# A change to a kernel

A Trainium2 kernel in raw Bass. Each change is traced through the code before it is run; then its result is given, and at the end why.

## The inputs

From the reference program:

~~~python
kernel_name = 'mk_adaln_ffn_d1_seqx_r4_3c47a5'
_drawn_inputs = setup_inputs
def setup_inputs(seed: int=0):
    np.random.seed(seed)
    _w = jnp.asarray
    def _rec_inputs():
        import jax
        import jax.numpy as jnp
        _rk = jax.random.key(seed)
        x = -7.109e-05 + 0.9999 * jax.random.normal(jax.random.fold_in(_rk, 1), (64, 64, 1024), jnp.float32)
        _lenS = 64 - jax.random.randint(jax.random.fold_in(_rk, 7), (64,), 0, max(1, 64 // 4) + 1, jnp.int32)
        _lenS2 = 64 - jax.random.randint(jax.random.fold_in(_rk, 8), (64,), 0, max(1, 64 // 4) + 1, jnp.int32)
        itok_B_0_15 = jax.random.randint(jax.random.fold_in(_rk, 11), (64,), 0, 16, jnp.int32)
        return (x, itok_B_0_15)
    x, itok_B_0_15 = _rec_inputs()
    def _L0_cond_setup():
        import jax, jax.numpy as jnp
        import numpy as np
        NUM_CONDITIONS = 16
        IN_CH = 64
        OUT_CH = 64
        B = 64
        T = 1024
        key = jax.random.key(seed)
        k_x, k_w, k_c = jax.random.split(key, 3)
        x = jax.random.normal(k_x, (B, IN_CH, T), dtype=jnp.float32)
        bound = float(np.sqrt(6.0 / IN_CH))
        weights = jax.random.uniform(k_w, (NUM_CONDITIONS, IN_CH, OUT_CH), dtype=jnp.float32, minval=-bound, maxval=bound)
        condition = jax.random.randint(k_c, (B,), 0, NUM_CONDITIONS, dtype=jnp.int64)
        return {'x': x, 'weights': weights, 'condition': condition}
    _L0_cond_all = _L0_cond_setup()
    _L0_cond_in = {k: v for k, v in _L0_cond_all.items() if k in ('weights',)}
    del _L0_cond_all
    def _L0_ffn_setup():
        import jax, jax.numpy as jnp
        import numpy as np
        import math
        B, S, IN, OUT = (4, 512, 1024, 1024)
        E, R, K = (8, 64, 128)
        SCALE = 64.0 / 64.0
        MULTIPLIER = 1.0
        key = jax.random.key(seed)
        ks = jax.random.split(key, 6)
        return {'x': jax.random.normal(ks[0], (B, S, IN), jnp.float32), 'W_org': jax.random.normal(ks[1], (OUT, IN), jnp.float32) * 0.02, 'lora_down': jax.random.normal(ks[2], (E, IN, R), jnp.float32) * 0.02, 'lora_up': jax.random.normal(ks[3], (E, R, OUT), jnp.float32) * 0.02, 'lora_keys': jax.random.normal(ks[4], (E, K), jnp.float32), 'Wq': jax.random.normal(ks[5], (K, IN), jnp.float32) * 0.02}
    _L0_ffn_all = _L0_ffn_setup()
    _L0_ffn_in = {k: v for k, v in _L0_ffn_all.items() if k in ('W_org', 'lora_down', 'lora_up', 'lora_keys', 'Wq')}
    del _L0_ffn_all
    return {'x': x, 'itok_B_0_15': itok_B_0_15, 'L0_cond_weights': _L0_cond_in['weights'], 'L0_ffn_W_org': _L0_ffn_in['W_org'], 'L0_ffn_lora_down': _L0_ffn_in['lora_down'], 'L0_ffn_lora_up': _L0_ffn_in['lora_up'], 'L0_ffn_lora_keys': _L0_ffn_in['lora_keys'], 'L0_ffn_Wq': _L0_ffn_in['Wq']}
def setup_inputs(seed=0):
    import zlib
    import numpy as np
    out = dict(_drawn_inputs(seed))
    spreads = {}
    factors = {'L0_ffn_lora_keys': 8.0, 'L0_ffn_Wq': 8.0}
    for name, (base, spread) in spreads.items():
        noise = np.random.default_rng([zlib.crc32(name.encode()), seed]).standard_normal(out[name].shape)
        drawn = base * np.exp(spread * noise) if base else spread * noise
        out[name] = jnp.asarray(drawn.astype(out[name].dtype))
    for name, factor in factors.items():
        out[name] = (out[name] * factor).astype(out[name].dtype)
    return out
~~~

## The kernel

This version passes the check below. Parts that the changes do not touch are left out, as marked.

~~~python
from contextlib import ExitStack
import concourse.bass as bass
from concourse import mybir
P = 128
F32 = mybir.dt.float32
F32R = mybir.dt.float32r
I32 = mybir.dt.int32
ALU = mybir.AluOpType
ACT = mybir.ActivationFunctionType
AX = mybir.AxisListType
PASSES = ((0, 0), (1, 0), (0, 1))
P1, P2, P6, P7, P5, P3, P4 = range(7)
# ... lines 13 to 24 left out
):
    B, C, IN = x.shape
    NCOND = cond_w.shape[0]
    OUT = w_org.shape[0]
    E, _, R = lora_down.shape
    K = wq.shape[0]
    ER = E * R
    BT = P // C
    T = B // BT
    NQ = T // 4
    NP = T // 2
    KC = IN // P
    EC = ER // P
    OC = OUT // P
    N = 512
    BQ = 4 * BT
    DP = 4
# ... lines 42 to 47 left out
    down_v = lora_down.rearrange("(n a) (k p) r -> n p (a k) r", n=DP, k=KC)
# ... lines 49 to 53 left out
    with ExitStack() as ctx:
# ... lines 55 to 58 left out
        def sem(name):
            return ctx.enter_context(nc.semaphore(name))
        tu = [at(f"tu_{s}", 28672 * n, [P, NS, 2, N], F32R) for n, s in enumerate("hl")]
        down = [at(f"down_{s}", 57344 + 16384 * n, [P, KC, ER], F32R) for n, s in enumerate("hl")]
        yq = [at(f"yq_{s}", 90112 + 16384 * n, [P, KC, N], F32R) for n, s in enumerate("hl")]
        y_full = at("y_full", 122880, [P, 8, 4, P])
# ... lines 65 to 69 left out
        wq_raw = at("wq_raw", 172032, [P, IN])
# ... lines 71 to 94 left out
        ident = small("ident", [P, P])
        ones_r = small("ones_r", [P, P], F32R)
        gate = small("gate", [P, E, KC])
        keys_sb = small("keys_sb", [E, K])
        keys_t = small("keys_t", [K, E])
# ... lines 100 to 113 left out
        h_ps = psum("h_ps", [P, 2, N])
        x_ps = psum("x_ps", [P, 2, N])
        w_ps = psum("w_ps", [P, 2, N])
        keys_ps = h_ps[:, 0, 0:E]
        gate_ps = h_ps[:, 1, 128:128 + KC * E].rearrange("p (k e) -> p k e", e=E)
        scores = h_ps[:, 1, 0:2 * BQ * E]
        cond_loaded = sem("cond_loaded")
        keys_loaded = sem("keys_loaded")
        x_loaded = [sem(f"x_loaded_{i}") for i in range(4)]
        cw_loaded = [sem(f"cw_loaded_{i}") for i in range(4)]
        down_loaded = [sem(f"down_loaded_{n}") for n in range(DP)]
        wq_loaded = sem("wq_loaded")
        up_loaded = [sem(f"up_loaded_{n}") for n in range(EC)]
# ... lines 127 to 135 left out
        keys_turned = sem("keys_turned")
        keys_ready = sem("keys_ready")
        gate_done = sem("gate_done")
        gate_ready = sem("gate_ready")
        down_hi = sem("down_hi")
        down_lo = [sem(f"down_lo_{n}") for n in range(DP)]
# ... lines 142 to 144 left out
        tu_lo_pool = sem("tu_lo_pool")
        y_done = sem("y_done")
# ... lines 147 to 155 stand in the diff
        z_lo = sem("z_lo")
        scores_done = sem("scores_done")
        scores_ready = sem("scores_ready")
# ... lines 159 to 164 left out
        h_done = sem("h_done")
        g_ready = sem("g_ready")
# ... lines 167 to 172 left out
        r4_ready = sem("r4_ready")
        c11_ready = sem("c11_ready")
        c12_ready = sem("c12_ready")
# ... lines 176 to 200 left out
        def raw_piece(n):
            return down_raw[n][:, :].rearrange("p (a k r) -> p a k r", a=EP, k=KC)
# ... lines 203 to 232 left out
        def _(sp):
            def load_x(t):
                i = t % 4
                if t >= 4:
                    sp.wait_ge(y_done, 2 * (t - 3))
                sp.dma_start(x_sb[:, i, :], x_v[t, :, :]).then_inc(x_loaded[i], 16)
            def load_cw(t):
                i = t % 4
                if t >= 4:
                    sp.wait_ge(cw_ready, t - 3)
# ... lines 243 to 248 stand in the diff
                t, r = n // 2, n % 2
                sp.wait_ge(*copied(n))
                sp.dma_start(y_dram[t // 2, :, 4 * r:4 * r + 4, t % 2, :],
                             y_full[:, n % 8, :, :]).then_inc(y_stored[n % 8], 16)
            def store_r(j, b, ready):
                sp.wait_ge(ready, j + 1)
                sp.dma_start(r_dram[j, :, b, :], blk[j % 2][:, b, :]).then_inc(r_stored[j % 2], 16)
            def load_org(c):
                if c < 4:
                    sp.wait_ge(y_done, 2 * (T - 3 + c))
                else:
                    sp.wait_ge(org_turned, 2 * (c - 3))
                sp.dma_start(x_sb[:, c % 4, :], org_v[c]).then_inc(org_loaded[c % 4], 16)
            def load_yb(p):
                for n in range(4 * p, 4 * p + 4):
                    sp.wait_ge(y_stored[n % 8], 16 * (n // 8 + 1))
# ... lines 265 to 271 left out
            def load_xb(p, h):
                sp.dma_start(blkx[:, h, :, :].rearrange("p n s -> p (n s)"), x_rows[p, h]).then_inc(xb_loaded[h], 16)
            def store_out(p, b, added):
                sp.wait_ge(x_added, 4 * p + added)
                h, n = b // 2, b % 2
                sp.dma_start(out_rows[p, h][:, n * N:(n + 1) * N], blk[p % 3][:, b, :]).then_inc(out_stored[p % 3], 16)
            load_x(0)
            load_x(1)
            sp.wait_ge(cond_loaded, 16)
            sp.wait_ge(first_steps, 1)
            load_cw(0)
# ... lines 283 to 303 stand in the diff
                load_cw(t)
                load_x(t)
            for q in range(NQ):
                j0, j1 = 2 * q, 2 * q + 1
# ... lines 308 to 323 left out
                if q == NQ - 1:
                    for s in (P1, P2, P4):
                        sp.wait_ge(ga_hi[s], NP - 1)
                        sp.wait_ge(ga_lo[s], NP - 1)
                    for s in range(4):
                        sp.wait_ge(s_ready[s], NP - 1)
# ... lines 330 to 346 left out
            for p in range(NP):
                store_out(p, 0, 1)
                store_out(p, 3, 2)
                if p + 2 < NP:
                    if p == 0:
                        sp.wait_ge(tb_hi, 7)
                        sp.wait_ge(tb_lo, 7)
                    else:
                        sp.wait_ge(out_stored[(p - 1) % 3], 64 * ((p - 1) // 3 + 1))
                    load_r(p + 2)
                    for n in (P1, P2, P4):
                        sp.wait_ge(ba_hi[n], p + 1)
                        sp.wait_ge(ba_lo[n], p + 1)
                    for n in range(4):
                        sp.wait_ge(bs_ready[n], p + 1)
# ... lines 362 to 367 left out
                    load_xb(p + 1, 1)
            for i in range(3):
# ... lines 370 to 381 stand in the diff
                if t >= 3:
                    pool.wait_ge(y_done, 2 * (t - 2))
                pool.tensor_copy(cws[:, t % 3, :, :, :],
                                 cw_sb[:, i, :, :].rearrange("p b (d h) -> p b h d", h=2)).then_inc(cw_ready, 1)
            def split_up(n, hi):
                pool.wait_ge(tu_hi, hi)
                pool.tensor_tensor(tu[1][:, n, :, :], TU[n], tu[0][:, n, :, :], ALU.subtract).then_inc(tu_lo_pool, 1)
            def split_down(n):
                pool.wait_ge(down_loaded[n], 16)
                pool.wait_ge(down_hi, n + 1)
                pool.tensor_tensor(down_piece(1, n), raw_piece(n), down_piece(0, n),
                                   ALU.subtract).then_inc(down_lo[n], 1)
# ... lines 394 to 400 left out
            pool.memset(ident[:, :], 0.0).then_inc(first_steps, 1)
            pool.memset(ones_r[:, :].bitcast(F32), 1.0).then_inc(first_steps, 1)
            pool.wait_ge(first_steps, 2)
            pool.affine_select(out=ident[:, :], in_=ident[:, :], compare_op=ALU.not_equal, fill=1.0,
                               base=0, pattern=[[-1, P]], channel_multiplier=1).then_inc(first_steps, 1)
# ... lines 406 to 432 stand in the diff
                add_x(p, 1, o12_ready)
# ... lines 434 to 441 stand in the diff
                for b in range(BT):
                    which = act.value_load(cond_sb[0:1, BT * t + b:BT * t + b + 1], min_val=0, max_val=NCOND - 1)
                    act.dma_start(cw_sb[b * C:(b + 1) * C, t % 4, b, :], cond_w[which, :, :]).then_inc(cw_loaded[t % 4], 16)
            def copy_y(n):
# ... lines 446 to 453 stand in the diff
                t, r = n // 2, n % 2
# ... lines 455 to 462 stand in the diff
            def split_z(q):
                act.wait_ge(z_ready, q + 1)
                copy(zs[:, 0, :], z[:, :], z_hi)
            def exps(q):
                act.wait_ge(sdiff_ready, q + 1)
                nc.scalar.activation(sexp[:, :, :], sdiff[:, :, :], ACT.Exp,
                                     scale=1.0 / (C * float(K) ** 0.5)).then_inc(sexp_ready, 1)
            def hi_block(j, n, h, c):
                act.wait_ge(g_ready, EC * (j // 2) + 2 * c + 2)
                if j == 0 and n == P1:
                    act.wait_ge(down_lo[2], 1)
                    act.wait_ge(down_lo[3], 1)
# ... lines 475 to 477 left out
            def hi_sum(j, n, s):
                act.wait_ge(s_ready[s], j + 1)
                if j >= 1:
                    act.wait_ge(up_done[n], j)
                copy(g_slot(0, n), g_sum(s), ga_hi[n])
            def take_r(j, b, after, ready):
                act.wait_ge(up_done[after], j + 1)
                if j < 2:
                    act.wait_ge(tu_hi, 6 + j)
                    act.wait_ge(tu_lo, 4 + j)
                else:
                    act.wait_ge(r_stored[j % 2], 64 * (j // 2))
                copy(blk[j % 2][:, b, :], x_ps[:, j % 2, :], ready)
            def split_up(n, value):
                act.wait_ge(tu_sum, value)
                copy(tu[0][:, n, :, :], TU[n], tu_hi)
            def split_org(n):
                copy(tb[0][n][:, :, :], TBF[n], tb_hi)
# ... lines 496 to 503 stand in the diff
                if c < 4:
                    copy(org_f[0][0][:, :, c * P:(c + 1) * P], y_ps[:, 0, :].rearrange("p (k n) -> p k n", k=4), org_a)
                else:
                    act.wait_ge(org_turned, 2 * c + 2)
                    copy(org_f[1][1][:, :, (c - 4) * P:(c - 3) * P],
# ... lines 509 to 514 left out
            def b_hi_sum(p, n, s):
# ... lines 516 to 518 left out
                copy(b_slot(0, n), b_sum(s), ba_hi[n])
            act.dma_start(cond_sb[:, :], cond_v).then_inc(cond_loaded, 16)
            act.dma_start(keys_sb[:, :], lora_keys).then_inc(keys_loaded, 16)
            act.wait_ge(cond_loaded, 16)
# ... lines 523 to 554 stand in the diff
                else:
                    take_org(0)
                if q == 0:
                    for m in range(EC):
# ... lines 559 to 564 stand in the diff
                else:
                    take_org(1)
                hi_block(j0, P1, 0, 0)
                hi_sum(j0, P7, 2)
                if q == 0:
                    split_up(P3, 0)
                if more:
                    copy_y(n + 4)
                    copy_y(n + 5)
                else:
                    take_org(2)
# ... lines 576 to 584 stand in the diff
                hi_block(j0, P2, 0, 1)
                if more:
                    copy_y(n + 7)
# ... lines 588 to 638 stand in the diff
                take_r(j1, 3, P5, r4_ready)
                if more:
                    split_y(n + 7)
                else:
                    act.wait_ge(up_done[P7], NP)
                    b_hi_block(0, P1, 0, 0)
                take_r(j1, 1, P3, c12_ready)
            act.wait_ge(up_done[P4], NP)
# ... lines 647 to 670 left out
        def _(dve):
            def sub(dst, a, b, done):
                nc.vector.tensor_tensor(dst, a, b, ALU.subtract).then_inc(done, 1)
            def add(dst, a, b, done):
                nc.vector.tensor_tensor(dst, a, b, ALU.add).then_inc(done, 1)
            def copy_y(n):
                dve.wait_ge(y_done, n + 1)
                nc.vector.tensor_copy(y_full[:, n % 8, :, :],
                                      y_bank(n).rearrange("p (k n) -> p k n", k=4)).then_inc(y_copied_dve, 1)
# ... lines 680 to 693 stand in the diff
                sub(down_piece(1, n), raw_piece(n), down_piece(0, n), down_lo[n])
            def gate_sums(q):
                dve.wait_ge(y_summed, 8 * q + 8)
                nc.vector.tensor_tensor(yg[:, :, :, :],
                                        ysum[:, :, :].rearrange("p k b -> p b k").unsqueeze(2).to_broadcast([P, BQ, E, KC]),
                                        gate[:, :, :].unsqueeze(1).to_broadcast([P, BQ, E, KC]),
                                        ALU.mult).then_inc(yg_ready, 1)
                dve.wait_ge(yg_ready, q + 1)
                if q >= 1:
                    dve.wait_ge(z_hi, q)
                nc.vector.tensor_reduce(z[:, :].rearrange("p (b e) -> p b e", b=BQ), yg[:, :, :, :], AX.X,
                                        ALU.add).then_inc(z_ready, 1)
            def split_z(q):
                dve.wait_ge(z_ready, q + 1)
                dve.wait_ge(z_hi, q + 1)
                sub(zs[:, 1, :], z[:, :], zs[:, 0, :], z_lo)
            def softmax_first(q):
                dve.wait_ge(scores_done, q + 1)
                nc.vector.tensor_reduce(ssb[:, :, :].rearrange("p b e -> p (b e)"),
                                        scores.rearrange("p (h n) -> p n h", h=2), AX.X,
                                        ALU.add).then_inc(scores_ready, 1)
                dve.wait_ge(scores_ready, q + 1)
                nc.vector.tensor_reduce(smax[:, :], ssb[:, :, :], AX.X, ALU.max).then_inc(smax_ready, 1)
                dve.wait_ge(smax_ready, q + 1)
                nc.vector.tensor_tensor(sdiff[:, :, :], ssb[:, :, :],
                                        smax[:, :].unsqueeze(2).to_broadcast([P, BQ, E]),
                                        ALU.subtract).then_inc(sdiff_ready, 1)
            def softmax_last(q):
# ... lines 722 to 732 left out
            def scale_h(q, m):
                dve.wait_ge(coef_ready, 2 * q + 2)
                dve.wait_ge(h_done, EC * q + m + 1)
                if q == 0 and m == 0:
                    dve.wait_ge(down_lo[0], 1)
                    dve.wait_ge(down_lo[1], 1)
                if q >= 1:
                    for n in ((P1,), (P2, P4))[m // 2]:
                        dve.wait_ge(ga_hi[n], 2 * q)
                nc.vector.tensor_tensor(g32[:, :, m, :].rearrange("p w (b d) -> p w b d", d=C),
                                        h_ps[:, m % 2, :].rearrange("p (w b d) -> p w b d", w=2, d=C),
                                        coef[:, m, :].rearrange("p (w b) -> p w b", w=2).unsqueeze(3).to_broadcast(
                                            [P, 2, BQ // 2, C]),
                                        ALU.mult).then_inc(g_ready, 1)
            def sum_1(j):
                dve.wait_ge(g_ready, EC * (j // 2) + 4)
                if j >= 1:
                    dve.wait_ge(ga_hi[P5], j)
                    dve.wait_ge(ga_lo[P5], j)
# ... lines 752 to 759 left out
            def sum_3(j):
                dve.wait_ge(g_ready, EC * (j // 2) + 2)
                if j >= 1:
                    dve.wait_ge(ga_hi[P7], j)
                    dve.wait_ge(ga_lo[P7], j)
                sub(g_sum(2), g_block(j, 0, 0), g_block(j, 1, 0), s_ready[2])
            def sum_4(j):
                dve.wait_ge(s_ready[1], j + 1)
                if j >= 1:
                    dve.wait_ge(ga_hi[P3], j)
                    dve.wait_ge(ga_lo[P3], j)
                sub(g_sum(3), g_block(j, 0, 1), g_sum(1), s_ready[3])
            def lo_block(j, n, h, c):
                dve.wait_ge(ga_hi[n], j + 1)
                dve.wait_ge(g_ready, EC * (j // 2) + 2 * c + 2)
                sub(g_slot(1, n), g_block(j, h, c), g_slot(0, n), ga_lo[n])
            def lo_sum(j, n, s):
                dve.wait_ge(ga_hi[n], j + 1)
                dve.wait_ge(s_ready[s], j + 1)
                sub(g_slot(1, n), g_sum(s), g_slot(0, n), ga_lo[n])
            def end_c11(j):
                dve.wait_ge(up_done[P2], j + 1)
                dve.wait_ge(r1_ready, j + 1)
                add(blk[j % 2][:, 0, :], w_ps[:, 0, :], blk[j % 2][:, 0, :], c11_ready)
            def end_c22(j):
                dve.wait_ge(up_done[P7], j + 1)
                dve.wait_ge(r4_ready, j + 1)
                add(blk[j % 2][:, 3, :], w_ps[:, 1, :], blk[j % 2][:, 3, :], c22_ready)
            def end_c21(j):
                dve.wait_ge(up_done[P4], j + 1)
                dve.wait_ge(r2_ready, j + 1)
                add(blk[j % 2][:, 2, :], w_ps[:, 1, :], blk[j % 2][:, 2, :], c21_ready)
            def split_up(n, value):
                dve.wait_ge(tu_hi, value)
                sub(tu[1][:, n, :, :], TU[n], tu[0][:, n, :, :], tu_lo)
            def split_org(n, value):
                dve.wait_ge(tb_hi, value)
                sub(tb[1][n][:, :, :], TBF[n], tb[0][n][:, :, :], tb_lo)
# ... lines 798 to 804 stand in the diff
                                      y_ps[:, 1, :].rearrange("p (k n) -> p k n", k=4)).then_inc(org_b, 1)
            def sum_org(c):
                cols = slice((c - 4) * P, (c - 3) * P)
                dve.wait_ge(org_turned, 2 * c + 1)
                dve.wait_ge(tb_lo, 1)
                b12 = y_ps[:, 0, :].rearrange("p (k n) -> p k n", k=4)
                sub(org_f[0][0][:, :, cols], b12, org_f[0][0][:, :, cols], t1_part)
                dve.wait_ge(org_c, c - 3)
                sub(org_f[0][1][:, :, cols], org_f[1][1][:, :, cols], b12, t3_part)
            def b_sum_1(p):
                dve.wait_ge(yb_loaded[p % 2], 32 * (p // 2 + 1))
                if p >= 1:
                    dve.wait_ge(ba_hi[P5], p)
                    dve.wait_ge(ba_lo[P5], p)
# ... lines 819 to 833 left out
            def b_sum_4(p):
                dve.wait_ge(bs_ready[1], p + 1)
                if p >= 1:
                    dve.wait_ge(ba_hi[P3], p)
                    dve.wait_ge(ba_lo[P3], p)
# ... lines 839 to 855 left out
            def end_o22(p):
                dve.wait_ge(base_done[P7], p + 1)
                dve.wait_ge(b4_ready, p + 1)
                add(blk[p % 3][:, 3, :], w_ps[:, 1, :], blk[p % 3][:, 3, :], o22_ready)
            def end_o21(p):
# ... lines 861 to 916 stand in the diff
                else:
                    take_org(2)
                if q == 0:
# ... lines 920 to 925 stand in the diff
                sum_1(j0)
                sum_2(j0)
                lo_block(j0, P2, 0, 1)
# ... lines 929 to 938 stand in the diff
                    sub(U21, U21, U22, tu_sum)
# ... lines 940 to 984 stand in the diff
            end_c21(NP - 1)
            b_lo_block(0, P2, 0, 1)
            split_org(P3, 3)
# ... lines 988 to 1028 left out
        def _(pe):
            def make_y(n):
# ... lines 1031 to 1038 left out
                elif n >= 8:
                    pe.wait_ge(*copied(n - 2))
                for k in range(4):
                    col = (4 * r + k) * P
                    mm = nc.tensor.matmul(y_bank(n)[:, k * P:(k + 1) * P], x_sb[:, i, col:col + P],
# ... lines 1044 to 1074 stand in the diff
                pe.wait_ge(ga_hi[n], j + 1)
                pe.wait_ge(ga_lo[n], j + 1)
                if j == 0:
                    pe.wait_ge(tu_hi, built)
                    if n in (P2, P3):
# ... lines 1080 to 1082 left out
                for e in range(2):
                    for i, (s, w) in enumerate(PASSES):
                        mm = nc.tensor.matmul(bank, ga[s][:, n, e, :], tu[w][:, n, e, :],
                                              start=(first and e == 0 and i == 0), stop=(e == 1 and i == 2),
                                              skip_group_check=True)
                mm.then_inc(up_done[n], 1)
            def up_1(j):
                if j >= 2:
                    pe.wait_ge(c12_ready, j - 1)
# ... lines 1092 to 1112 left out
            def turn_org(c):
# ... lines 1114 to 1123 left out
                for a in range(2):
                    for k in range(4):
                        col = (4 * a + k) * P
                        mm = nc.tensor.transpose(y_ps[:, a, k * P:(k + 1) * P], x_sb[:, c % 4, col:col + P], ident[:, :])
                    mm.then_inc(org_turned, 1)
            def base_product(p, n, bank, first, built):
# ... lines 1130 to 1134 left out
                for k in range(4):
                    for i, (s, w) in enumerate(PASSES):
                        mm = nc.tensor.matmul(bank, ba[s][n][:, k, :], tb[w][n][:, k, :],
                                              start=(first and k == 0 and i == 0), stop=(k == 3 and i == 2),
                                              skip_group_check=True)
                mm.then_inc(base_done[n], 1)
            def base_1(p):
# ... lines 1142 to 1145 left out
                else:
                    pe.wait_ge(c12_ready, NP)
# ... lines 1148 to 1163 left out
            def base_5(p):
                pe.wait_ge(b2_ready, p + 1)
                base_product(p, P5, x_ps[:, p % 2, :], False, 6)
            def base_3(p):
                pe.wait_ge(b4_ready, p + 1)
                base_product(p, P3, x_ps[:, p % 2, :], False, 3)
            def base_4(p):
# ... lines 1171 to 1200 stand in the diff
                    turn_org(4)
                up_6(j0)
                up_7(j0)
                if not more:
                    turn_org(5)
                up_5(j0)
                up_1(j1)
                if not more:
                    turn_org(6)
                up_3(j0)
                up_4(j0)
# ... lines 1212 to 1219 stand in the diff
                up_3(j1)
                up_4(j1)
# ... lines 1222 to 1249 left out
~~~

## The check

Each version is built for the chip and then run in the instruction-level simulator with its race detector on. The run must end, and the outputs must be finite and agree with the reference within bounds. A version can fail by a data race, a semaphore race, a deadlock, NaN or inf, wrong values, a read of memory that it has not written, or a refusal by the build. The simulator fills memory that was never written with NaN and refuses most reads of bytes that still belong to an earlier tile.

## Change 1, to the kernel above

~~~diff
--- before.py
+++ after.py
@@ -147,9 +147,9 @@
         y_copied = sem("y_copied")
         y_copied_dve = sem("y_copied_dve")
         y_summed = sem("y_summed")
-        y_hi = sem("y_hi")
-        y_lo_dve = sem("y_lo_dve")
-        y_lo_pool = sem("y_lo_pool")
+        y_hi = [sem(f"y_hi_{r}") for r in range(2)]
+        y_lo = [sem(f"y_lo_{r}") for r in range(2)]
+        h_part = sem("h_part")
         yg_ready = sem("yg_ready")
         z_ready = sem("z_ready")
         z_hi = sem("z_hi")
@@ -243,6 +243,8 @@
                 for b in range(BT):
                     which = sp.value_load(cond_sb[0:1, BT * t + b:BT * t + b + 1], min_val=0, max_val=NCOND - 1)
                     sp.dma_start(cw_sb[b * C:(b + 1) * C, i, b, :], cond_w[which, :, :]).then_inc(cw_loaded[i], 16)
+            def load_down(n):
+                sp.dma_start(raw_piece(n).rearrange("p a k r -> p (a k) r"), down_v[n]).then_inc(down_loaded[n], 16)
             def load_up(n):
                 sp.dma_start(up_raw[:, n, :, :].rearrange("p h s -> p (h s)"), up_v[n]).then_inc(up_loaded[n], 16)
             def store_y(n):
@@ -283,21 +285,25 @@
             load_x(2)
             load_cw(2)
             load_x(3)
+            load_down(0)
+            load_down(1)
             sp.dma_start(wq_raw[:, :], wq).then_inc(wq_loaded, 16)
             load_cw(4)
             load_x(4)
+            load_down(2)
+            load_down(3)
             store_y(0)
             store_y(1)
+            load_cw(5)
+            load_x(5)
             load_up(0)
+            load_up(1)
             store_y(2)
             store_y(3)
-            load_up(1)
-            load_cw(5)
-            load_x(5)
+            load_up(2)
+            load_up(3)
             store_y(4)
             store_y(5)
-            load_up(2)
-            load_up(3)
             store_y(6)
             store_y(7)
             for t in (6, 7):
@@ -370,12 +376,10 @@
                 sp.wait_ge(out_stored[i], 64 * ((NP - 1 - i) // 3 + 1))
         @block.gpsimd
         def _(pool):
-            def split_y(n):
-                t = n // 2
-                i = t % 4
-                pool.wait_ge(y_hi, n + 1)
-                pool.tensor_tensor(yq[1][:, 4:8, i * P:(i + 1) * P], y_full[:, n % 8, :, :],
-                                   yq[0][:, 4:8, i * P:(i + 1) * P], ALU.subtract).then_inc(y_lo_pool, 1)
+            def split_y(t):
+                pool.wait_ge(y_hi[1], t + 1)
+                pool.tensor_tensor(yq[1][:, 4:8, t * P:(t + 1) * P], y_full[:, 2 * t + 1, :, :],
+                                   yq[0][:, 4:8, t * P:(t + 1) * P], ALU.subtract).then_inc(y_lo[1], 1)
             def turn_cw(t):
                 i = t % 4
                 pool.wait_ge(cw_loaded[i], 16 * BT * (t // 4 + 1))
@@ -406,27 +410,23 @@
             turn_cw(0)
             turn_cw(1)
             turn_cw(2)
-            split_y(1)
             turn_cw(3)
-            split_y(3)
             turn_cw(4)
-            split_y(5)
-            split_y(7)
+            split_down(1)
+            for t in range(4):
+                split_y(t)
             turn_cw(5)
-            split_down(1)
-            turn_cw(6)
             split_down(2)
             split_down(3)
             for q in range(NQ - 1):
                 if q == 0:
+                    turn_cw(6)
                     split_up(P2, 2)
                     turn_cw(7)
                     split_up(P3, 3)
                 else:
                     for m in range(4):
                         turn_cw(4 * (q + 1) + m)
-                for i in range(4):
-                    split_y(8 * (q + 1) + 2 * i + 1)
             for p in range(NP):
                 add_x(p, 0, o11_ready)
                 add_x(p, 3, o22_ready)
@@ -434,8 +434,6 @@
                 add_x(p, 2, o21_ready)
         @block.scalar
         def _(act):
-            def load_down(n):
-                act.dma_start(raw_piece(n).rearrange("p a k r -> p (a k) r"), down_v[n]).then_inc(down_loaded[n], 16)
             def copy(dst, src, done):
                 nc.scalar.activation(dst, src, ACT.Copy).then_inc(done, 1)
             def load_cw(t):
@@ -446,8 +444,8 @@
                 t, r = n // 2, n % 2
                 act.wait_ge(y_done, n + 1)
                 if n >= 8:
-                    act.wait_ge(y_summed, n - 7)
-                    act.wait_ge((y_lo_dve, y_lo_pool)[r], t - 3)
+                    act.wait_ge(y_summed, max(n - 7, 8))
+                    act.wait_ge(y_lo[r], t - 3)
                     act.wait_ge(y_stored[n % 8], 16 * (n // 8))
                 copy(y_full[:, n % 8, :, :], y_bank(n).rearrange("p (k n) -> p k n", k=4), y_copied)
             def split_y(n):
@@ -455,8 +453,8 @@
                 i = t % 4
                 act.wait_ge(*copied(n))
                 if n >= 8:
-                    act.wait_ge(h_done, EC * (n // 8))
-                copy(yq[0][:, 4 * r:4 * r + 4, i * P:(i + 1) * P], y_full[:, n % 8, :, :], y_hi)
+                    act.wait_ge(*((h_part, n // 8) if r == 0 else (h_done, EC * (n // 8))))
+                copy(yq[0][:, 4 * r:4 * r + 4, i * P:(i + 1) * P], y_full[:, n % 8, :, :], y_hi[r])
             def split_down(n):
                 act.wait_ge(down_loaded[n], 16)
                 copy(down_piece(0, n), raw_piece(n), down_hi)
@@ -496,8 +494,8 @@
             def take_org(c):
                 act.wait_ge(org_turned, 2 * c + 1)
                 if c == 0:
-                    act.wait_ge(y_lo_dve, T)
-                    act.wait_ge(y_lo_pool, T)
+                    act.wait_ge(y_lo[0], T)
+                    act.wait_ge(y_lo[1], T)
                     act.wait_ge(y_summed, 2 * T)
                     for n in range(8):
                         act.wait_ge(y_stored[n], 16 * NQ)
@@ -523,32 +521,25 @@
             act.wait_ge(first_steps, 1)
             load_cw(1)
             load_cw(3)
-            load_down(0)
-            load_down(1)
             copy_y(0)
             split_y(0)
-            split_y(1)
             copy_y(2)
             split_y(2)
-            split_y(3)
-            split_down(0)
             copy_y(4)
             split_y(4)
-            split_y(5)
-            load_down(2)
+            split_down(0)
             copy_y(6)
             split_y(6)
-            split_y(7)
-            load_down(3)
             split_down(1)
-            split_z(0)
+            for t in range(4):
+                split_y(2 * t + 1)
             split_down(2)
-            exps(0)
             split_down(3)
             for q in range(NQ):
                 j0, j1 = 2 * q, 2 * q + 1
                 n = 8 * (q + 1)
                 more = q < NQ - 1
+                split_z(q)
                 if more:
                     copy_y(n)
                     copy_y(n + 1)
@@ -559,6 +550,7 @@
                         act.wait_ge(up_loaded[m], 16)
                     split_up(P1, 0)
                     split_up(P2, 0)
+                exps(q)
                 if more:
                     copy_y(n + 2)
                     copy_y(n + 3)
@@ -576,9 +568,11 @@
                 if q == 0:
                     split_up(P6, 3)
                     split_up(P7, 3)
-                if q == 0:
                     split_up(P5, 3)
                 if more:
+                    split_y(n)
+                    split_y(n + 2)
+                    split_y(n + 4)
                     copy_y(n + 6)
                 else:
                     take_org(3)
@@ -588,51 +582,43 @@
                 hi_sum(j0, P6, 1)
                 hi_sum(j0, P5, 0)
                 take_r(j0, 0, P1, r1_ready)
-                hi_sum(j0, P3, 3)
-                if more:
-                    split_y(n)
+                if more:
+                    split_y(n + 6)
                     if q == 0:
                         split_up(P4, 4)
                 else:
                     act.wait_ge(org_a, 4)
                     split_org(P1)
                 hi_block(j1, P1, 0, 0)
+                hi_sum(j0, P3, 3)
                 take_r(j0, 2, P6, r2_ready)
                 hi_block(j0, P4, 1, 1)
-                if more:
-                    split_y(n + 1)
-                else:
+                if not more:
                     take_org(4)
+                take_r(j0, 3, P5, r4_ready)
                 hi_sum(j1, P6, 1)
-                take_r(j0, 3, P5, r4_ready)
-                if more:
-                    split_y(n + 2)
-                    split_z(q + 1)
-                else:
+                if not more:
                     take_org(5)
                 hi_block(j1, P2, 0, 1)
                 take_r(j1, 0, P1, r1_ready)
                 hi_sum(j1, P5, 0)
+                take_r(j0, 1, P3, c12_ready)
+                if more:
+                    split_y(n + 1)
+                hi_sum(j1, P7, 2)
                 if more:
                     split_y(n + 3)
-                take_r(j0, 1, P3, c12_ready)
-                hi_sum(j1, P7, 2)
-                if more:
-                    split_y(n + 4)
                 else:
                     take_org(6)
                     act.wait_ge(org_b, 4)
                     split_org(P2)
                 hi_sum(j1, P3, 3)
                 take_r(j1, 2, P6, r2_ready)
-                if more:
-                    split_y(n + 5)
-                else:
+                if not more:
                     take_org(7)
                 hi_block(j1, P4, 1, 1)
                 if more:
-                    split_y(n + 6)
-                    exps(q + 1)
+                    split_y(n + 5)
                 else:
                     act.wait_ge(org_c, 4)
                     split_org(P3)
@@ -680,14 +666,17 @@
             def sum_y(n):
                 t, r = n // 2, n % 2
                 dve.wait_ge(*copied(n))
+                if n >= 8:
+                    dve.wait_ge(yg_ready, n // 8)
                 nc.vector.tensor_reduce(ysum[:, 4 * r:4 * r + 4, BT * (t % 4):BT * (t % 4) + BT],
                                         y_full[:, n % 8, :, :].rearrange("p k (b d) -> p k b d", b=BT),
                                         AX.X, ALU.add).then_inc(y_summed, 1)
             def split_y(n):
-                i = (n // 2) % 4
-                dve.wait_ge(y_hi, n + 1)
-                sub(yq[1][:, 0:4, i * P:(i + 1) * P], y_full[:, n % 8, :, :],
-                    yq[0][:, 0:4, i * P:(i + 1) * P], y_lo_dve)
+                t, r = n // 2, n % 2
+                i = t % 4
+                dve.wait_ge(y_hi[r], t + 1)
+                sub(yq[1][:, 4 * r:4 * r + 4, i * P:(i + 1) * P], y_full[:, n % 8, :, :],
+                    yq[0][:, 4 * r:4 * r + 4, i * P:(i + 1) * P], y_lo[r])
             def split_down(n):
                 dve.wait_ge(down_loaded[n], 16)
                 dve.wait_ge(down_hi, n + 1)
@@ -798,7 +787,7 @@
             def take_org(c):
                 dve.wait_ge(org_turned, 2 * c + 2)
                 if c == 0:
-                    dve.wait_ge(y_lo_pool, T)
+                    dve.wait_ge(y_lo[1], T)
                     for n in range(8):
                         dve.wait_ge(y_stored[n], 16 * NQ)
                 nc.vector.tensor_copy(org_f[1][0][:, :, c * P:(c + 1) * P],
@@ -861,56 +850,57 @@
                 dve.wait_ge(base_done[P4], p + 1)
                 dve.wait_ge(b2_ready, p + 1)
                 add(blk[p % 3][:, 2, :], w_ps[:, 1, :], blk[p % 3][:, 2, :], o21_ready)
+            dve.wait_ge(keys_turned, 1)
+            nc.vector.tensor_copy(keys_t[:, :], keys_ps).then_inc(keys_ready, 1)
             for i in range(4):
                 copy_y(2 * i + 1)
                 split_y(2 * i)
-                if i == 1:
+                if i == 2:
                     split_down(0)
-                elif i < 3:
-                    sum_y(2 * i)
-            dve.wait_ge(keys_turned, 1)
-            nc.vector.tensor_copy(keys_t[:, :], keys_ps).then_inc(keys_ready, 1)
-            for n in (1, 2, 3, 5, 6, 7):
+            for n in range(8):
                 sum_y(n)
             dve.wait_ge(gate_done, 1)
             nc.vector.tensor_copy(gate[:, :, :].rearrange("p e k -> p k e"), gate_ps).then_inc(gate_ready, 1)
             dve.wait_ge(gate_ready, 1)
-            gate_sums(0)
-            split_z(0)
-            softmax_first(0)
-            softmax_last(0)
             for q in range(NQ):
                 j0, j1 = 2 * q, 2 * q + 1
                 n = 8 * (q + 1)
                 more = q < NQ - 1
                 if q > 0:
                     end_c21(j0 - 1)
-                scale_h(q, 0)
+                gate_sums(q)
+                if q > 0:
+                    split_y(n - 3)
+                    split_y(n - 1)
+                split_z(q)
                 if more:
                     sum_y(n)
                     sum_y(n + 1)
                 else:
                     take_org(0)
-                scale_h(q, 1)
-                sum_3(j0)
-                lo_block(j0, P1, 0, 0)
-                lo_sum(j0, P7, 2)
                 if q == 0:
                     split_up(P1, 1)
                     dve.wait_ge(tu_lo, 1)
                     sub(U11, U12, U11, tu_sum)
+                softmax_first(q)
+                softmax_last(q)
+                scale_h(q, 0)
+                scale_h(q, 1)
                 if more:
                     sum_y(n + 2)
                     sum_y(n + 3)
                 else:
                     take_org(1)
+                sum_3(j0)
+                lo_block(j0, P1, 0, 0)
+                lo_sum(j0, P7, 2)
+                sum_3(j1)
                 if q == 0:
                     dve.wait_ge(tu_sum, 1)
                     sub(U12, U22, U12, tu_sum)
                     dve.wait_ge(tu_lo_pool, 2)
                     dve.wait_ge(tu_sum, 2)
                     sub(U22, U22, U11, tu_sum)
-                scale_h(q, 2)
                 if more:
                     sum_y(n + 4)
                     sum_y(n + 5)
@@ -920,6 +910,11 @@
                     split_up(P6, 4)
                     split_up(P7, 5)
                     split_up(P5, 6)
+                if more:
+                    split_y(n)
+                    split_y(n + 2)
+                    split_y(n + 4)
+                scale_h(q, 2)
                 scale_h(q, 3)
                 if not more:
                     take_org(3)
@@ -929,10 +924,10 @@
                 lo_sum(j0, P6, 1)
                 sum_4(j0)
                 lo_sum(j0, P5, 0)
-                end_c11(j0)
                 if more:
                     sum_y(n + 6)
                     sum_y(n + 7)
+                end_c11(j0)
                 lo_sum(j0, P3, 3)
                 if q == 0:
                     dve.wait_ge(tu_sum, 3)
@@ -940,45 +935,35 @@
                     split_up(P4, 7)
                 lo_block(j1, P1, 0, 0)
                 if more:
-                    split_y(n)
+                    split_y(n + 6)
                 else:
                     split_org(P1, 1)
                 sum_1(j1)
                 sum_2(j1)
-                sum_3(j1)
                 lo_block(j0, P4, 1, 1)
-                if more:
-                    gate_sums(q + 1)
-                else:
+                end_c22(j0)
+                if not more:
                     sum_org(4)
-                end_c22(j0)
                 lo_sum(j1, P6, 1)
                 lo_block(j1, P2, 0, 1)
-                if more:
-                    split_z(q + 1)
-                else:
+                sum_4(j1)
+                if not more:
                     sum_org(5)
-                sum_4(j1)
+                end_c21(j0)
                 lo_sum(j1, P5, 0)
                 if more:
-                    split_y(n + 2)
-                end_c21(j0)
+                    split_y(n + 1)
                 lo_sum(j1, P7, 2)
+                if more:
+                    split_y(n + 3)
+                else:
+                    sum_org(6)
+                end_c11(j1)
+                lo_sum(j1, P3, 3)
+                lo_block(j1, P4, 1, 1)
                 if not more:
-                    sum_org(6)
-                lo_sum(j1, P3, 3)
-                if more:
-                    split_y(n + 4)
-                    softmax_first(q + 1)
-                end_c11(j1)
-                lo_block(j1, P4, 1, 1)
-                if more:
-                    split_y(n + 6)
-                else:
                     sum_org(7)
                 end_c22(j1)
-                if more:
-                    softmax_last(q + 1)
             split_org(P2, 2)
             dve.wait_ge(up_done[P7], NP)
             b_lo_block(0, P1, 0, 0)
@@ -1044,31 +1029,44 @@
                                           cws[:, t % 3, :, :, :].rearrange("p b h d -> p (b h d)"),
                                           start=True, stop=True)
                 mm.then_inc(y_done, 1)
-            def make_h(q, m):
-                if m == 1:
-                    pe.wait_ge(gate_ready, 1)
-                    pe.wait_ge(scores_ready, q + 1)
-                if EC * q + m >= 2:
-                    pe.wait_ge(g_ready, EC * q + m - 1)
-                if q == 0:
-                    pe.wait_ge(down_hi, m + 1)
-                    pe.wait_ge(down_lo[m], 1)
+            def make_h(q, a, r):
+                bank = (x_ps, h_ps)[a]
+                pe.wait_ge(y_hi[r], 4 * q + 4)
+                pe.wait_ge(y_lo[r], 4 * q + 4)
+                if r == 0:
+                    if a == 0:
+                        pe.wait_ge(c12_ready, 2 * q)
+                    else:
+                        pe.wait_ge(scores_ready, q + 1)
+                        pe.wait_ge(g_ready, EC * q)
+                for m in range(2):
+                    if q == 0 and r == 0:
+                        pe.wait_ge(down_hi, 2 * a + m + 1)
+                        pe.wait_ge(down_lo[2 * a + m], 1)
+                    col = (2 * a + m) * P
+                    for k in range(4 * r, 4 * r + 4):
+                        for i, (s, w) in enumerate(PASSES):
+                            mm = nc.tensor.matmul(bank[:, m, :], down[w][:, k, col:col + P], yq[s][:, k, :],
+                                                  start=(k == 0 and i == 0), stop=(k == KC - 1 and i == 2),
+                                                  skip_group_check=True)
+                    if r == 1:
+                        mm.then_inc(h_done, 1)
+                if a == 1 and r == 0:
+                    mm.then_inc(h_part, 1)
+            def make_gate():
+                pe.wait_ge(keys_ready, 1)
+                pe.wait_ge(wq_loaded, 16)
                 for k in range(KC):
-                    if m == 0 and k == 0:
-                        pe.wait_ge(y_hi, 8 * q + 7)
-                        pe.wait_ge(y_lo_dve, 4 * q + 4)
-                    if m == 0 and k == 4:
-                        pe.wait_ge(y_hi, 8 * q + 8)
-                        pe.wait_ge(y_lo_pool, 4 * q + 4)
-                    for i, (s, w) in enumerate(PASSES):
-                        mm = nc.tensor.matmul(h_ps[:, m % 2, :], down[w][:, k, m * P:(m + 1) * P], yq[s][:, k, :],
-                                              start=(k == 0 and i == 0), stop=(k == KC - 1 and i == 2))
-                mm.then_inc(h_done, 1)
+                    mm = nc.tensor.matmul(gate_ps[:, k, :], wq_raw[:, k * P:(k + 1) * P], keys_t[:, :],
+                                          start=True, stop=True)
+                mm.then_inc(gate_done, 1)
             def make_scores(q):
                 pe.wait_ge(z_hi, q + 1)
                 pe.wait_ge(z_lo, q + 1)
                 if q >= 1:
                     pe.wait_ge(g_ready, EC * q)
+                else:
+                    pe.wait_ge(gate_ready, 1)
                 nc.tensor.matmul(scores, ones_r[:, :], zs[:, :, :].rearrange("p h n -> p (h n)"),
                                  start=True, stop=True).then_inc(scores_done, 1)
             def up_product(j, n, bank, first, built):
@@ -1171,30 +1169,27 @@
                 pe.wait_ge(o22_ready, p + 1)
                 base_product(p, P4, w_ps[:, 1, :], False, 7)
             pe.wait_ge(first_steps, 4)
+            pe.wait_ge(keys_loaded, 16)
+            nc.tensor.transpose(keys_ps, keys_sb[:, :], ident[0:E, 0:E]).then_inc(keys_turned, 1)
             for n in range(8):
                 make_y(n)
-                if n == 3:
-                    pe.wait_ge(keys_loaded, 16)
-                    nc.tensor.transpose(keys_ps, keys_sb[:, :], ident[0:E, 0:E]).then_inc(keys_turned, 1)
-            pe.wait_ge(keys_ready, 1)
-            pe.wait_ge(wq_loaded, 16)
-            for k in range(KC):
-                mm = nc.tensor.matmul(gate_ps[:, k, :], wq_raw[:, k * P:(k + 1) * P], keys_t[:, :],
-                                      start=True, stop=True)
-            mm.then_inc(gate_done, 1)
             for q in range(NQ):
                 j0, j1 = 2 * q, 2 * q + 1
                 n = 8 * (q + 1)
                 more = q < NQ - 1
-                for m in range(EC):
-                    make_h(q, m)
-                    if q == 0 and m == 0:
-                        make_scores(0)
-                    if more:
-                        make_y(n + 2 * m)
-                        make_y(n + 2 * m + 1)
-                    else:
-                        turn_org(m)
+                for a in range(2):
+                    for r in range(2):
+                        m = 2 * a + r
+                        make_h(q, a, r)
+                        if m == 0 and q == 0:
+                            make_gate()
+                        if m == 1:
+                            make_scores(q)
+                        if more:
+                            make_y(n + 2 * m)
+                            make_y(n + 2 * m + 1)
+                        else:
+                            turn_org(m)
                 up_1(j0)
                 up_2(j0)
                 if not more:
@@ -1212,8 +1207,6 @@
                 if not more:
                     turn_org(7)
                 up_6(j1)
-                if more:
-                    make_scores(q + 1)
                 up_2(j1)
                 up_5(j1)
                 up_7(j1)
~~~

### Trace

1. The hunks in order.
 - Semaphores: `y_hi` and `y_lo` become lists of two by half r, and `h_part` is new.
 - SP: takes `load_down`; the order of down, wq, up, cw and x loads changes.
 - Pool: `split_y(t)` runs only for t = 0..3, and `split_down` and `turn_cw` move.
 - ACT helpers: the waits in `copy_y`, `split_y` and `take_org` change.
 - ACT program: `split_z(q)`, `exps(q)` and the y splits move into the q loop, and some sums and takes are reordered.
 - DVE helpers: `sum_y` waits on `yg_ready`; `split_y` handles both halves.
 - DVE program: gate, softmax and `scale_h` are reordered.
 - PE: `make_h(q, a, r)` uses `bank = (x_ps, h_ps)[a]`; `make_gate` is new; the keys transpose comes first; `make_scores` runs after m == 1.

2. Constants. C = 64, so BT = 2, T = 32, NQ = 8, NP = 16, BQ = 8. ER = 8·64 = 512, so EC = 4; IN = 1024, so KC = 8. `h_ps` and `x_ps` are each two banks of 512 fp32.

3. Is `y_lo[1]` met by two producers? Pool raises it for t = 0..3, to 4. DVE raises it from n = 9, after `dve.wait_ge(y_hi[r], t + 1)` with value 5. ACT's fifth `y_hi[1]` comes from `split_y(9)`, which waits `h_done` 4, and those matmuls follow `pe.wait_ge(y_lo[r], 4 * q + 4)`. Pool's four therefore precede DVE's first. `y_lo[0]` has DVE alone and each `y_hi[r]` has ACT alone. No ambiguous count here.

4. Slot reuse in y_full. `copy_y(8)` waits `y_summed` max(1, 8) = 8, `y_lo[0]` 1 and `y_stored[0]` 16. `copy_y(9)` waits `y_lo[1]` 1, Pool's read of slot 1. In the last group, n = 63, t = 31: `y_summed` 56, `y_lo[1]` 28 and `y_stored[7]` 112. All earlier readers of each slot are covered. `sum_y(8)` overwrites ysum after `yg_ready` 1, the read by `gate_sums(0)`.

5. Reuse of yq. Half r = 0 is rewritten after `h_part` n//8. `h_part` fires on the last matmul of a == 1, r == 0, behind the a == 0 pass; the Trainium skill's TensorE page says matmuls complete in program order, so k = 0..3 is finished. Half r = 1 waits `h_done` 4·(n//8), the end of both r = 1 passes. Both close.

6. Start-up, looking for a cycle. PE transposes keys after `first_steps` 4 and `keys_loaded`, and DVE's first act is the copy to `keys_t`. DVE then copies and splits n = 0, 2, 4 and meets `split_down(0)`, needing `down_hi` 1, which ACT gives after `split_y(4)`. Pool's `split_down(1)` needs `down_hi` 2, given by ACT after `split_y(6)`; that needs `make_y(6)`, whose cw t = 3 Pool turned earlier. Then Pool's `split_y(0..3)` match ACT's odd splits. `make_h(0,0,0)` needs `down_lo[0]` and `down_lo[1]`, both available. `make_gate` follows and raises `gate_done`; DVE raises `gate_ready`, `z_ready` and, after `z_hi`, `z_lo`. `make_scores(0)` can run. No cycle up to here.

7. First trip of make_h, banks. For a = 0, m = 0, 1: `bank[:, m, :]` is `x_ps[:, 0]` and `x_ps[:, 1]`, columns `col = (2 * a + m) * P` = 0 and 128 of down, so h blocks 0 and 1 lie in x_ps. For a = 1 blocks 2 and 3 lie in `h_ps[:, 0]` and `h_ps[:, 1]`. The r = 1 passes add two `h_done` increments each: 1, 2 for blocks 0, 1 and 3, 4 for blocks 2, 3.

8. Which bank does the consumer read? `scale_h(q, m)` is printed in the kernel and in no hunk: `h_ps[:, m % 2, :].rearrange(...)`. The hunk headers agree that nothing changes there: `@@ -680,14 +666,17` leaves an offset of -11, and the next is `@@ -798,7 +787,7`, the same -11. So `scale_h(0,0)` reads `h_ps[:, 0]` and `scale_h(0,1)` reads `h_ps[:, 1]`, after `h_done` 1 and 2. Those counts announce blocks 0 and 1 in x_ps. The read has the right count and the wrong tensor.

9. What is PE doing to h_ps at that time? After `make_scores(0)` and `make_y(10)`, `make_y(11)`, PE runs `make_h(0,1,0)`. Its guards are `y_hi[0]` 4, `y_lo[0]` 4, `scores_ready` 1, `g_ready` 0, `down_hi` 3 and 4, `down_lo[2]` and `down_lo[3]`. None waits for `scale_h(0,0)`; `g_ready` ≥ EC·0 is empty. It opens `h_ps[:, 0]` with `start=(k == 0 and i == 0)`, writes 12 matmuls there and 12 in `h_ps[:, 1]`.

10. Does DVE wait for those writes? DVE passes `softmax_first(0)`, whose first reduction raises `scores_ready` and thereby may release PE. It continues with smax, sdiff, ACT's exps and `softmax_last`, then `scale_h(0,0)` waits only `coef_ready` 2 and `h_done` 1 (plus `down_lo[0]`, `down_lo[1]` at q = 0). `h_done` 1 was raised by `make_h(0,0,1)`, which PE issued before `make_scores(0)`. No wait of `scale_h(0,0)` covers a matmul of `make_h(0,1,*)`. Lines 722 to 732 are unseen, but they are untouched softmax code and nothing printed links them to PE's h_ps writes; the only counts those matmuls raise are `h_part` 1 and `h_done` 3, 4.

11. The pair is thus DVE reading `h_ps[:, 0, :]`, all 128 partitions and 512 columns, against PE writing the same bank. The PSUM page says a TensorE write with a VectorE read of one bank and quadrant is a collision that hardware neither stalls nor arbitrates. `scale_h(0,1)` against `h_ps[:, 1]` repeats it.

12. Could it be wrong values only? If every PE write happened to finish first, blocks 2 and 3 would be scaled as 0 and 1, and the output would be wrong. But no wait enforces that, and the race detector works before any output comparison. Could the read instead meet never-written bytes? If PE were late, bank 0 would hold only the keys columns, but `make_h(0,1,0)` is released by `scores_ready`, several dependent instructions before the read, so the overlap or the late read is the likelier state. For q ≥ 1 the same missing order returns with `g_ready` 4·q.

13. Remaining places. x_ps is reused by `make_h(q,0,0)` after `c12_ready` 2·q, the last take from the previous pair's x_ps. Aliasing of wq_raw, up_raw and the raw down pieces with other buffers is in omitted lines and cannot be settled. `make_gate` writes `h_ps[:, 1]` columns 128 to 191, and the scores matmul waits `gate_ready` at q = 0, so the gate copy precedes it.

14. Ranking. The certain defect is that `scale_h` stays on h_ps while the first half of h moved to x_ps. It is met first as an unordered read of `h_ps[:, 0]` beside the matmuls of `make_h(0,1,0)`, a data race and a bank conflict. Wrong values are the second form. No deadlock or count fault precedes it on the printed lines.

Verdict before the run: it fails with a data race (chance of passing: 3 in 100).

### Result

The version read memory that it had not written, or went out of bounds.

~~~text
RuntimeError: Attempt to read data for psum tensor h_ps (id: 2) accessed memory that's partially uninitialized
~~~

## Trying a fix

Step 8 found it: `scale_h(0,0)` reads `h_ps[:, 0]`, while `make_h` put block 0 in `x_ps`. The message's `h_ps` fits step 12's late case: bank 0 holds only the keys columns. The read must choose its tensor by `m // 2`.

~~~diff
--- before.py
+++ after.py
@@ -730,5 +730,5 @@
                         dve.wait_ge(ga_hi[n], 2 * q)
                 nc.vector.tensor_tensor(g32[:, :, m, :].rearrange("p w (b d) -> p w b d", d=C),
-                                        h_ps[:, m % 2, :].rearrange("p (w b d) -> p w b d", w=2, d=C),
+                                        (x_ps, h_ps)[m // 2][:, m % 2, :].rearrange("p (w b d) -> p w b d", w=2, d=C),
                                         coef[:, m, :].rearrange("p (w b) -> p w b", w=2).unsqueeze(3).to_broadcast(
                                             [P, 2, BQ // 2, C]),
~~~

Each `scale_h(q, m)` then reads the bank whose last matmul raised `h_done` to `EC * q + m + 1`. `up_1` reuses `x_ps` only after `ga_hi[P1]`, which follows `g_ready` of blocks 0 and 1; `make_h(q,0,0)` waits `c12_ready` 2·q. No count changes. The remaining risk is a second fault behind the first: the moved loads may overlap buffers in left-out lines, and the reordered sums and takes rest partly on unprinted waits. That keeps the chance well below certain. Chance of passing: 77 in 100.

The patched version deadlocked.

~~~text
DeadlockException: Deadlock detected!
simulate(): machine quiescent with 7 timeline(s) still parked — deadlock:
  Core 0: ACT waits for DVE, DVE waits for ACT.
  Core 0: ACT is stuck at I-2289 (Activation, kernel.py:438): tu_sum (Sem154) is 3 and must be >= 4. DVE I-3760 (TensorTensor, kernel.py:659) would add 1, but comes 2 instructions after I-3757, where DVE is stuck.
  Core 0: DVE is stuck at I-3757 (EventSemaphore, just before kernel.py:659): ga_hi_5 (Sem190) is 0 and must be >= 1. ACT I-2294 (Activation, kernel.py:438) would add 1, but comes 3 instructions after I-2289, where ACT is stuck; 15 more instructions would add to it.
[cut]
~~~

### A second try, on top of the first

The `h_ps` fault is gone; a second one that it hid shows. ACT stands in `split_up(P4, 4)` with `tu_sum` 3 of 4. The fourth increment is DVE's `sub(U21, U21, U22, tu_sum)`, behind `lo_sum(j0, P3, 3)`, which waits `ga_hi[P3]` 1 (`P3` is 5). ACT gives that in `hi_sum(j0, P3, 3)`, which change 1 moved behind `split_up(P4, 4)`. ACT's sum must go back in front; that keeps DVE's order whole. The same kind of slip stands at q = 7: `sum_org(4)` now follows `end_c22(j0)`, which needs `r4_ready`, hence `up_5(j0)`. PE issues that after `turn_org(5)`, which overwrites the `y_ps` that `sum_org(4)` reads and so likely waits for it in left-out lines. `sum_org(4)` must precede `end_c22(j0)`.

~~~diff
--- before.py
+++ after.py
@@ -583,4 +583,5 @@
                 hi_sum(j0, P5, 0)
                 take_r(j0, 0, P1, r1_ready)
+                hi_sum(j0, P3, 3)
                 if more:
                     split_y(n + 6)
@@ -591,5 +592,4 @@
                     split_org(P1)
                 hi_block(j1, P1, 0, 0)
-                hi_sum(j0, P3, 3)
                 take_r(j0, 2, P6, r2_ready)
                 hi_block(j0, P4, 1, 1)
@@ -942,7 +942,7 @@
                 sum_2(j1)
                 lo_block(j0, P4, 1, 1)
-                end_c22(j0)
                 if not more:
                     sum_org(4)
+                end_c22(j0)
                 lo_sum(j1, P6, 1)
                 lo_block(j1, P2, 0, 1)
~~~

`hi_sum(j0, P3, 3)` needs only `s_ready[3]`, given by `sum_4(j0)` ahead of DVE's stop, and `up_done[P3]` of the trip before. DVE then reaches the fourth `tu_sum`. At q = 7 `sum_org(4)` needs `org_c` 1 from `take_org(4)`, ahead of the take of `P5`. No count changes. The printed order of `turn_org(6)` and `turn_org(7)` closes too. Left-out SP order and buffer overlaps may still hide a race. Chance of passing: 76 in 100.

The patched version passed the check.

The pass confirms that the unwritten read and the cycle at q = 0 are cured, in simulation only, since no chip ran it. The swap of `sum_org(4)` and `end_c22(j0)` guesses at left-out waits of `turn_org(5)`, and no run tested it alone. The patch gives up the change's later place for `hi_sum(j0, P3, 3)` and earlier `end_c22(j0)`.

## Why change 1 failed

A matmul's count covers a read of matmul output only if the operand names what the counted matmul, or one that PE issued before it, wrote. The rule about unwritten bytes is the check's, and the message reports that it was broken. Before the change every block m went to `h_ps[:, m % 2, :]`, where `scale_h` reads, and `g_ready` guarded the bank's reuse.

The read would harm a chip too, though this was not run there: blocks 0 and 1 would be scaled from the wrong bank, and the Trainium skill's PSUM page says that a VectorE read colliding with a TensorE write mostly returns wrong data.

The second fault rests on each engine running its program in order: two engines deadlock when each holds, behind its own wait, the increment that the other awaits. Before the change ACT made the P3 sum ahead of `split_up(P4, 4)`, and DVE ran `sum_org(4)` ahead of `end_c22(j0)`.

The trace in hindsight. Step 8 found the cause; step 12 chose the wrong form, and step 14 ranked the race first on that ground. Step 12 set up the right case, "bank 0 would hold only the keys columns", then dismissed it because `scores_ready` releases `make_h(0,1,0)` early.

That is only one of its guards. PE must also pass `make_y(10)` and `make_y(11)`, and `pe.wait_ge(down_lo[2 * a + m], 1)` needs Pool's `split_down(2)` and `split_down(3)`, queued behind `turn_cw(5)`. Weighing these would have made the unwritten read at least as probable as a race. The printed code alone fixes no timing.

Step 14's "No deadlock" holds only for what comes earlier. The trace's search for a cycle stopped at `make_scores(0)` in step 6; the run of the first try met one later at q = 0, between one of the sums that step 1 lists as reordered and `split_up(P4, 4)`. No step compared ACT's and DVE's new orders there or at q = 7. Step 6 also has a slip that changes nothing: before `split_down(0)` DVE splits n = 0, 2, 4, but it copies n = 1, 3, 5. So has step 1: ACT's y splits for n of 8 and more stood in the q loop before the change and only moved within it, and those for n below 8 stay in front of it.

The bank conflict and wrong values the trace also named are gone in the patched version.

To carry over. When a change moves a producer's output to another PSUM tensor, check every unchanged consumer's operand as well as its wait. If the old tensor is not yet fully written at the first read, weigh all the guards of its next writer before forecasting a race rather than an unwritten read. When it also reorders two engines' programs, follow their waits on each other to the last trip.
